# Moving bucket waits off the tensor engine in phase A, and prefetching the three phase C matrices into separate staging buffers with a reordered prologue

A Trainium2 kernel in raw Bass, reviewed for correctness before it was run.

## The reference

~~~python
import numpy as np
import jax
import jax.numpy as jnp
def _softmax(x, axis=-1):
    return jax.nn.softmax(x, axis=axis)
def _gelu(x):
    return jax.nn.gelu(x, approximate=True)
def _silu(x):
    return jax.nn.silu(x)
def _sigmoid(x):
    return jax.nn.sigmoid(x)
def _layernorm(x, axis=-1, eps=1e-05):
    m = jnp.mean(x, axis=axis, keepdims=True)
    v = jnp.var(x, axis=axis, keepdims=True)
    return (x - m) / jnp.sqrt(v + eps)
def _scatter_add(tgt, idx, src, axis=0):
    return tgt.at[idx].add(src)
def _segment_sum(src, seg, n):
    return jax.ops.segment_sum(src, seg, n)
kernel_name = 'mk_gnn_resnorm_d2_gnn_r8_bf14f5'
def setup_inputs(seed: int=0):
    np.random.seed(seed)
    _w = jnp.asarray
    def _rec_inputs():
        import jax
        import jax.numpy as jnp
        _gk = jax.random.key(seed)
        x = -6.415e-05 + 1 * jax.random.normal(jax.random.fold_in(_gk, 1), (1250, 512), jnp.float32)
        _s = jax.random.randint(jax.random.fold_in(_gk, 2), (10000,), 0, 1250, jnp.int32)
        _d = jax.random.randint(jax.random.fold_in(_gk, 3), (10000,), 0, 1250, jnp.int32)
        _loop = jnp.arange(1250, dtype=jnp.int32)
        src = jnp.concatenate([_s, _d, _loop])
        dst = jnp.concatenate([_d, _s, _loop])
        _o = jnp.argsort(dst, stable=True)
        src = src[_o]
        dst = dst[_o]
        edge_attr_4 = 0.000998654 + 0.999792 * jax.random.normal(jax.random.fold_in(_gk, 12), (21250, 4), jnp.float32)
        return (x, src, dst, edge_attr_4)
    x, src, dst, edge_attr_4 = _rec_inputs()
    def _L0_gnn_setup():
        import jax, jax.numpy as jnp
        import numpy as np
        N_NODES = 2500
        N_EDGES = 40000
        D = 512
        L = 3
        key = jax.random.key(seed)
        ks = jax.random.split(key, 6)
        x = jax.random.normal(ks[0], (N_NODES, D), dtype=jnp.float32)
        Ws_self = jax.random.normal(ks[1], (L, D, D), dtype=jnp.float32) * 0.05
        Ws_neigh = jax.random.normal(ks[2], (L, D, D), dtype=jnp.float32) * 0.05
        bs = jax.random.normal(ks[3], (L, D), dtype=jnp.float32) * 0.05
        src = jax.random.randint(ks[4], (N_EDGES,), 0, N_NODES, dtype=jnp.int64)
        dst = jax.random.randint(ks[5], (N_EDGES,), 0, N_NODES, dtype=jnp.int64)
        return {'x': x, 'Ws_self': Ws_self, 'Ws_neigh': Ws_neigh, 'bs': bs, 'src': src, 'dst': dst}
    _L0_gnn_all = _L0_gnn_setup()
    _L0_gnn_in = {k: v for k, v in _L0_gnn_all.items() if k in ('Ws_self', 'Ws_neigh', 'bs')}
    del _L0_gnn_all
    def _L1_gnn_setup():
        import jax, jax.numpy as jnp
        import numpy as np
        EPS = 1e-05
        def _ln(x, g, b):
            m = x.mean(-1, keepdims=True)
            v = ((x - m) ** 2).mean(-1, keepdims=True)
            return (x - m) / jnp.sqrt(v + EPS) * g + b
        def _mlp(x, W0, b0, W1, b1, g, b):
            h = jax.nn.silu(x @ W0 + b0)
            return _ln(h @ W1 + b1, g, b)
        NG, NM, E, D, H = (8192, 40962, 24576, 512, 512)
        key = jax.random.key(seed)
        ks = jax.random.split(key, 16)
        def lin(k, i, o):
            return (jax.random.normal(k, (i, o), jnp.float32) / np.sqrt(i)).astype(jnp.float32)
        inp = {'grid_nfeat': jax.random.normal(ks[0], (NG, D), jnp.float32), 'mesh_nfeat': jax.random.normal(ks[1], (NM, D), jnp.float32), 'edge_index': jax.random.randint(ks[2], (2, E), 0, NM), 'mesh2grid_efeat': jax.random.normal(ks[3], (E, 4), jnp.float32), 'emb_W0': lin(ks[4], 4, H), 'emb_b0': jnp.zeros(H, jnp.float32), 'emb_W1': lin(ks[5], H, D), 'emb_b1': jnp.zeros(D, jnp.float32), 'emb_g': jnp.ones(D, jnp.float32), 'emb_b': jnp.zeros(D, jnp.float32), 'edge_W0': lin(ks[6], 3 * D, H), 'edge_b0': jnp.zeros(H, jnp.float32), 'edge_W1': lin(ks[7], H, D), 'edge_b1': jnp.zeros(D, jnp.float32), 'edge_g': jnp.ones(D, jnp.float32), 'edge_beta': jnp.zeros(D, jnp.float32), 'node_W0': lin(ks[8], 2 * D, H), 'node_b0': jnp.zeros(H, jnp.float32), 'node_W1': lin(ks[9], H, D), 'node_b1': jnp.zeros(D, jnp.float32), 'node_g': jnp.ones(D, jnp.float32), 'node_beta': jnp.zeros(D, jnp.float32)}
        return inp
    _L1_gnn_all = _L1_gnn_setup()
    _L1_gnn_in = {k: v for k, v in _L1_gnn_all.items() if k in ('mesh_nfeat', 'emb_W0', 'emb_b0', 'emb_W1', 'emb_b1', 'emb_g', 'emb_b', 'edge_W0', 'edge_b0', 'edge_W1', 'edge_b1', 'edge_g', 'edge_beta', 'node_W0', 'node_b0', 'node_W1', 'node_b1', 'node_g', 'node_beta')}
    del _L1_gnn_all
    return {'x': x, 'src': src, 'dst': dst, 'edge_attr_4': edge_attr_4, 'L0_gnn_Ws_self': _L0_gnn_in['Ws_self'], 'L0_gnn_Ws_neigh': _L0_gnn_in['Ws_neigh'], 'L0_gnn_bs': _L0_gnn_in['bs'], 'L1_gnn_mesh_nfeat': _L1_gnn_in['mesh_nfeat'], 'L1_gnn_emb_W0': _L1_gnn_in['emb_W0'], 'L1_gnn_emb_b0': _L1_gnn_in['emb_b0'], 'L1_gnn_emb_W1': _L1_gnn_in['emb_W1'], 'L1_gnn_emb_b1': _L1_gnn_in['emb_b1'], 'L1_gnn_emb_g': _L1_gnn_in['emb_g'], 'L1_gnn_emb_b': _L1_gnn_in['emb_b'], 'L1_gnn_edge_W0': _L1_gnn_in['edge_W0'], 'L1_gnn_edge_b0': _L1_gnn_in['edge_b0'], 'L1_gnn_edge_W1': _L1_gnn_in['edge_W1'], 'L1_gnn_edge_b1': _L1_gnn_in['edge_b1'], 'L1_gnn_edge_g': _L1_gnn_in['edge_g'], 'L1_gnn_edge_beta': _L1_gnn_in['edge_beta'], 'L1_gnn_node_W0': _L1_gnn_in['node_W0'], 'L1_gnn_node_b0': _L1_gnn_in['node_b0'], 'L1_gnn_node_W1': _L1_gnn_in['node_W1'], 'L1_gnn_node_b1': _L1_gnn_in['node_b1'], 'L1_gnn_node_g': _L1_gnn_in['node_g'], 'L1_gnn_node_beta': _L1_gnn_in['node_beta']}
def reference(x, src, dst, edge_attr_4, L0_gnn_Ws_self, L0_gnn_Ws_neigh, L0_gnn_bs, L1_gnn_mesh_nfeat, L1_gnn_emb_W0, L1_gnn_emb_b0, L1_gnn_emb_W1, L1_gnn_emb_b1, L1_gnn_emb_g, L1_gnn_emb_b, L1_gnn_edge_W0, L1_gnn_edge_b0, L1_gnn_edge_W1, L1_gnn_edge_b1, L1_gnn_edge_g, L1_gnn_edge_beta, L1_gnn_node_W0, L1_gnn_node_b0, L1_gnn_node_W1, L1_gnn_node_b1, L1_gnn_node_g, L1_gnn_node_beta):
    import jax
    import jax.numpy as jnp
    def _L0_gnn_ref(x, Ws_self, Ws_neigh, bs, src, dst):
        import jax, jax.numpy as jnp
        import numpy as np
        N_NODES = 2500
        N_EDGES = 40000
        D = 512
        L = 3
        n = x.shape[0]
        deg = jax.ops.segment_sum(jnp.ones_like(dst, dtype=x.dtype), dst, num_segments=n)
        inv_deg = (1.0 / jnp.clip(deg, 1.0))[:, None]
        h = x
        n_layers = Ws_self.shape[0]
        for l in range(n_layers):
            neigh = jax.ops.segment_sum(h[src], dst, num_segments=n) * inv_deg
            h = h @ Ws_self[l] + neigh @ Ws_neigh[l] + bs[l]
            if l != n_layers - 1:
                h = jax.nn.relu(h)
        return h
    def _L1_gnn_ref(grid_nfeat, mesh_nfeat, edge_index, mesh2grid_efeat, emb_W0, emb_b0, emb_W1, emb_b1, emb_g, emb_b, edge_W0, edge_b0, edge_W1, edge_b1, edge_g, edge_beta, node_W0, node_b0, node_W1, node_b1, node_g, node_beta):
        import jax, jax.numpy as jnp
        import numpy as np
        EPS = 1e-05
        def _ln(x, g, b):
            m = x.mean(-1, keepdims=True)
            v = ((x - m) ** 2).mean(-1, keepdims=True)
            return (x - m) / jnp.sqrt(v + EPS) * g + b
        def _mlp(x, W0, b0, W1, b1, g, b):
            h = jax.nn.silu(x @ W0 + b0)
            return _ln(h @ W1 + b1, g, b)
        NG, NM, E, D, H = (8192, 40962, 24576, 512, 512)
        e = _mlp(mesh2grid_efeat, emb_W0, emb_b0, emb_W1, emb_b1, emb_g, emb_b)
        src = edge_index[0]
        dst = edge_index[1]
        e_in = jnp.concatenate([e, mesh_nfeat[src], grid_nfeat[dst]], axis=-1)
        e_new = _mlp(e_in, edge_W0, edge_b0, edge_W1, edge_b1, edge_g, edge_beta) + e
        agg = jax.ops.segment_sum(e_new, dst, num_segments=grid_nfeat.shape[0])
        n_in = jnp.concatenate([grid_nfeat, agg], axis=-1)
        n_new = _mlp(n_in, node_W0, node_b0, node_W1, node_b1, node_g, node_beta) + grid_nfeat
        return n_new
    edge_index = jnp.stack([src, dst])
    x = _layernorm(x + _L0_gnn_ref(x, L0_gnn_Ws_self, L0_gnn_Ws_neigh, L0_gnn_bs, src, dst), axis=-1)
    x = _layernorm(x + _L1_gnn_ref(x, L1_gnn_mesh_nfeat, edge_index, edge_attr_4, L1_gnn_emb_W0, L1_gnn_emb_b0, L1_gnn_emb_W1, L1_gnn_emb_b1, L1_gnn_emb_g, L1_gnn_emb_b, L1_gnn_edge_W0, L1_gnn_edge_b0, L1_gnn_edge_W1, L1_gnn_edge_b1, L1_gnn_edge_g, L1_gnn_edge_beta, L1_gnn_node_W0, L1_gnn_node_b0, L1_gnn_node_W1, L1_gnn_node_b1, L1_gnn_node_g, L1_gnn_node_beta), axis=-1)
    return x
_drawn_inputs = setup_inputs
def setup_inputs(seed=0):
    import zlib
    import numpy as np
    out = dict(_drawn_inputs(seed))
    spreads = {'L1_gnn_emb_b0': (0.0, 0.1),
     'L1_gnn_emb_b1': (0.0, 0.1),
     'L1_gnn_emb_g': (1.0, 0.2),
     'L1_gnn_emb_b': (0.0, 0.1),
     'L1_gnn_edge_b0': (0.0, 0.1),
     'L1_gnn_edge_b1': (0.0, 0.1),
     'L1_gnn_edge_g': (1.0, 0.2),
     'L1_gnn_edge_beta': (0.0, 0.1),
     'L1_gnn_node_b0': (0.0, 0.8),
     'L1_gnn_node_b1': (0.0, 0.8),
     'L1_gnn_node_g': (1.0, 0.2),
     'L1_gnn_node_beta': (0.0, 0.1)}
    factors = {}
    for name, (base, spread) in spreads.items():
        noise = np.random.default_rng([zlib.crc32(name.encode()), seed]).standard_normal(out[name].shape)
        drawn = base * np.exp(spread * noise) if base else spread * noise
        out[name] = jnp.asarray(drawn.astype(out[name].dtype))
    for name, factor in factors.items():
        out[name] = (out[name] * factor).astype(out[name].dtype)
    return out
~~~

## The kernel before

This version passed the check below.

Parts that the change does not touch are left out, as marked.

~~~python
from contextlib import ExitStack
import concourse.bass as bass
from concourse import mybir
F32 = mybir.dt.float32
F32R = mybir.dt.float32r
BF16 = mybir.dt.bfloat16
I32 = mybir.dt.int32
I16 = mybir.dt.int16
ALU = mybir.AluOpType
ACT = mybir.ActivationFunctionType
AX = mybir.AxisListType
ds = bass.ds
P = 128
N = 1250
E = 21250
D = 512
A4 = 4
KC = D // P
NB = 10
NPB = N // NB
EP, EC = 125, E // 125
TILES = (E + NB * P) // P
REC = 8
F_DST, F_SRC, F_DSTG, F_ATTR = 0, 1, 2, 3
STK = 32
EPS = 1e-5
SCAT = 17
GROUP = 4
GROUPS = TILES // GROUP
SQUARE_BLOCKS = (slice(0, 3), slice(1, 4), slice(2, 4), slice(0, 4, 3))
# ... lines 31 to 38 left out
class Chain:
    def __init__(self, engine, sem):
        self.engine, self.sem, self.n = engine, sem, 0
    def after(self, ins):
        self.n += 1
        ins.then_inc(self.sem, 1)
        self.engine.wait_ge(self.sem, self.n)
def rows(vector):
    return vector.rearrange("(a n) -> a n", a=1)
def columns(vector):
    return vector.rearrange("(k p) -> p k", p=P)
def chunked(matrix):
    return matrix.rearrange("(k p) n -> p k n", p=P)
def phase_a(nc, ctx, t, scratch, keep):
    def sb(name, shape, dt=F32):
        return ctx.enter_context(nc.sbuf_tensor("a_" + name, shape, dt))
    def sem(name):
        semaphores.append(nc.alloc_semaphore("a_" + name))
        return semaphores[-1]
    semaphores = []
    bank = [ctx.enter_context(nc.psum_tensor(f"a_bank{i}", [P, 512], F32)) for i in range(8)]
# ... lines 60 to 91 left out
    with ExitStack() as early:
        w1 = [early.enter_context(nc.sbuf_tensor(f"a_w1_{i}", [P, KC, D], F32)) for i in range(2)]
# ... lines 94 to 104 left out
        sem(n) for n in ("centred", "turned", "turned_out", "gains_ok", "bias_mm", "cols_ok"))
    job_mm, job_copied, job_out_ok, square_mm = (sem(n) for n in ("job_mm", "job_copied", "job_out_ok", "square_mm"))
    row_out_ok = sem("row_out_ok")
    job_out = [sem(f"job_out{i}") for i in range(2)]
    mesh_in = [sem(f"mesh_in{i}") for i in range(2)]
    mesh_stored = [sem(f"mesh_stored{i}") for i in range(2)]
    mesh_turned, mesh_t_ok, mesh_mm, mesh_ok = (sem(n) for n in ("mesh_turned", "mesh_t_ok", "mesh_mm", "mesh_ok"))
    hot_ok, count_mm, counts_out = sem("hot_ok"), sem("count_mm"), sem("counts_out")
    counts_copied, wiped = sem("counts_copied"), sem("wiped")
    matrices = [("square1", w1t[0], w1t[0]), ("fold_edge", w1gt[0], w0a), ("square2", w1t[1], w1t[1]),
                ("fold_node1", w1gt[0], wnb), ("fold_node2", w1gt[1], wnb)]
    vectors = [("lin1", cols[0][:, 0], w1t[0]), ("fold_edge_b", cols[0][:, 1], w0a), ("lin2", cols[1][:, 0], w1t[1]),
               ("edge_shift", cols[0][:, 2], w0a), ("node_r1", cols[0][:, 1], wnb),
               ("node_r2", cols[1][:, 1], wnb), ("node_count", shift_sum, wnb)]
    NJ = len(matrices) * KC
    ctx.callback(nc.all_engine_barrier)
    ctx.callback(lambda: nc.clear_and_free_semaphores(semaphores))
    block = ctx.enter_context(nc.Block())
    @block.sync
    def _(sp):
# ... lines 125 to 127 left out
        sp.wait_ge(dve_const, 3)
        sp.dma_start(scratch["records"].rearrange("(p t) f -> p (t f)", p=P), pads[:]).then_inc(pads_out, 16)
        sp.dma_start(w1[0][:], chunked(t["L1_gnn_emb_W1"])).then_inc(weights_in, 16)
        sp.dma_start(w1[1][:], chunked(t["L1_gnn_edge_W1"])).then_inc(weights_in, 16)
        sp.dma_start(w0a[:], chunked(t["L1_gnn_edge_W0"][0:D, :])).then_inc(weights_in, 16)
        sp.dma_start(w0b[:], chunked(t["L1_gnn_edge_W0"][D:2 * D, :])).then_inc(weights_in, 16)
        sp.dma_start(wnb[:], chunked(t["L1_gnn_node_W0"][D:2 * D, :])).then_inc(weights_in, 16)
        for i, names in enumerate((("emb_b1", "emb_g", "emb_b"), ("edge_b1", "edge_g", "edge_beta"))):
            for j, name in enumerate(names):
# ... lines 137 to 140 left out
        sp.dma_start(k["h"][:], t["x"].rearrange("(b p) d -> p b d", p=NPB)).then_inc(next_in, 16)
        sp.dma_start(k["w0"][:], chunked(t["L0_gnn_Ws_self"][0])).then_inc(next_in, 16)
        sp.dma_start(k["w1"][:], chunked(t["L0_gnn_Ws_neigh"][0])).then_inc(next_in, 16)
        for j in range(NJ):
            name, i = matrices[j // KC][0], j % KC
            sp.wait_ge(job_out_ok, j + 1)
            sp.dma_start(scratch[name][i * P:(i + 1) * P, :], jobs_out[j % 2][:]).then_inc(job_out[j % 2], 16)
        for r in range(len(vectors)):
            sp.wait_ge(row_out_ok, r + 1)
            sp.dma_start(rows(scratch[vectors[r][0]]), rows_out[r % 2][:]).then_inc(job_out[r % 2], 16)
        with sp.Fori(0, NB // 2 - 1) as i:
            for u in range(2):
                sp.wait_ge(mesh_turned, 2 * i + u + 1)
                sp.dma_start(mesh[u][:], t["L1_gnn_mesh_nfeat"][ds((2 * i + 2 + u) * NPB, NPB), :]).then_inc(mesh_in[u], 16)
            for u in range(2):
                sp.wait_ge(mesh_ok, 2 * i + u + 1)
                sp.dma_start(scratch["mesh_table"][ds((2 * i + u) * NPB, NPB), :], mesh_out[u][:]).then_inc(mesh_stored[u], 16)
        for u in range(2):
            n = NB - 2 + u
            sp.wait_ge(mesh_ok, n + 1)
            sp.dma_start(scratch["mesh_table"][n * NPB:(n + 1) * NPB, :], mesh_out[u][:]).then_inc(mesh_stored[u], 16)
        for u in range(2):
            sp.wait_ge(scattered[u], 16 * EC // 2)
        sp.dma_start(recs[:], scratch["records"].rearrange("(p t) f -> p t f", p=P)).then_inc(recs_in, 16)
        for u in range(2):
            sp.wait_ge(job_out[u], 16 * (NJ // 2) + 16 * ((len(vectors) + 1 - u) // 2))
            sp.wait_ge(mesh_stored[u], 16 * NB // 2)
        sp.wait_ge(next_in, 48)
    @block.gpsimd
    def _(pool):
        pool.iota(dst_grid[:], [[1, P]], base=0, channel_multiplier=0).then_inc(pool_const, 1)
        pool.iota(src_grid[:], [[NPB, NB], [1, P]], base=0, channel_multiplier=0).then_inc(pool_const, 1)
        pool.iota(tile_no[:], [[1, TILES + 1]], base=0, channel_multiplier=0,
                  allow_small_or_imprecise_dtypes=True).then_inc(pool_const, 1)
        pool.iota(k["grid"][:], [[1, P]], base=0, channel_multiplier=0,
                  allow_small_or_imprecise_dtypes=True).then_inc(pool_const, 1)
        pool.wait_ge(dve_const, 2)
        pool.affine_select(out=k["ident"][:], in_=k["ident"][:], compare_op=ALU.not_equal, fill=1.0, base=0,
                           pattern=[[-1, P]], channel_multiplier=1).then_inc(pool_const, 1)
        pool.affine_select(out=before[:], in_=before[:], compare_op=ALU.is_gt, fill=0.0, base=0,
                           pattern=[[1, P]], channel_multiplier=-1).then_inc(pool_const, 1)
        def stage(u, j, fixed):
            at = slice((2 * j + u) * SCAT, (2 * j + u + 1) * SCAT) if fixed else ds((2 * j + u) * SCAT, SCAT)
            if not fixed:
# ... lines 185 to 192 left out
                pool.indirect_dma_start(scratch["records"], bass.IndirectOffsetOnAxis(ap=stage_row[u][:, c:c + 1], axis=0),
                                        stage_rec[u][:, c, :], None).then_inc(scattered[u], 16)
        pool.wait_ge(pads_out, 16)
        pool.wait_ge(rows_ok, 1)
        for u in range(2):
            stage(u, 0, True)
        with pool.Fori(1, EC // (2 * SCAT)) as j:
            for u in range(2):
                stage(u, j, False)
    @block.vector
    def _(dve):
        chain = Chain(dve, dve_chain)
        dve.memset(k["ident"][:], 0.0).then_inc(dve_const, 1)
        dve.memset(before[:], 1.0).then_inc(dve_const, 1)
        chain.after(dve.memset(pads[:], 0.0))
        dve.memset(pads[:].rearrange("p (t f) -> p t f", f=REC)[:, :, F_DST:F_DST + 1], -1.0).then_inc(dve_const, 1)
        dve.memset(ones[:], 1.0).then_inc(dve_const, 1)
        dve.memset(ones16[:], 1.0).then_inc(dve_const, 1)
        dve.memset(zeros16[:], 0.0).then_inc(dve_const, 1)
# ... lines 212 to 268 left out
        dve.tensor_scalar(k["tile_bucket1"][:], tile_bucket[:, :TILES], 1.0, None, ALU.add)
        dve.tensor_copy(k["bucket_end"][:], ends_i[:]).then_inc(tables_ok, 1)
        dve.wait_ge(weights_in, 80)
        dve.wait_ge(vecs_in, 96)
# ... lines 273 to 297 left out
        dve.tensor_scalar(k["floor"][:], bank[3][:, 0:2], 1.0 / D, EPS, ALU.mult, ALU.add).then_inc(dve_const, 1)
        def mesh_copy(n, u, fixed):
            if not fixed:
                dve.wait_ge(mesh_stored[u], (n - u) * 8)
# ... lines 302 to 322 left out
    def _(act):
# ... lines 324 to 335 left out
        for r in range(len(vectors)):
            act.wait_ge(job_mm, NJ + r + 1)
            act.wait_ge(job_out[r % 2], 16 * (NJ // 2) + 16 * (r // 2))
            act.activation(rows_out[r % 2][:], bank[r % 2][0:1, :], ACT.Copy).then_inc(row_out_ok, 1)
        def mesh_copy(n, u, fixed):
            if not fixed:
                act.wait_ge(mesh_mm, n - 1)
            act.wait_ge(mesh_turned, n + 1)
            act.activation(mesh_t[u][:, :, 0:NPB],
                           bank[4 + u][:].rearrange("p (k n) -> p k n", k=KC)[:, :, 0:NPB], ACT.Copy).then_inc(mesh_t_ok, 1)
        for u in range(2):
            mesh_copy(u, u, True)
        with act.Fori(1, NB // 2) as i:
            for u in range(2):
                mesh_copy(2 * i + u, u, False)
        act.wait_ge(tables_ok, 1)
        for c in range(NB):
            if c < NB - 1:
                act.wait_ge(count_mm, act.value_load(k["bucket_end"][0:1, c:c + 1], min_val=1, max_val=TILES))
            else:
                act.wait_ge(count_mm, TILES)
            for b in range(3):
                lo, hi = b * 512, min((b + 1) * 512, NB * P)
                act.activation(k["adj"][:, c, lo:hi], bank[b][:, 0:hi - lo], ACT.Copy)
            act.activation(k["degree"][:, c:c + 1], bank[3][:, 0:1], ACT.Copy).then_inc(counts_copied, 1)
            if c < NB - 1:
                act.wait_ge(counts_copied, c + 1)
                for b in range(3):
                    act.activation(bank[b][:], zeros16[:], ACT.Copy)
                act.activation(bank[3][:, 0:2], zeros16[:, 0:2], ACT.Copy).then_inc(wiped, 1)
    @block.tensor
    def _(pe):
# ... lines 368 to 397 left out
        for r in range(len(vectors)):
# ... lines 399 to 405 left out
            last.then_inc(job_mm, 1)
        def turn(n, u, fixed):
            pe.wait_ge(mesh_in[u], 16 if fixed else (n - u) * 8 + 16)
            if not fixed:
                pe.wait_ge(mesh_t_ok, n - 1)
            for c in range(KC):
                last = pe.transpose(bank[4 + u][:, c * P:c * P + NPB], mesh[u][:, c * P:(c + 1) * P], k["ident"][0:NPB, 0:NPB])
            last.then_inc(mesh_turned, 1)
        def multiply(n, u, fixed):
            pe.wait_ge(mesh_t_ok, n + 1)
            if not fixed:
# ... lines 417 to 428 left out
            for u in range(2):
                multiply(2 * i + u, u, False)
        pe.wait_ge(dve_const, 7)
        pe.wait_ge(row_out_ok, len(vectors))
        pe.wait_ge(tables_ok, 1)
        for b in range(4):
            pe.matmul(bank[b][:], zeros16[:, 0:P], zeros16[:], start=True, stop=False, skip_group_check=True)
        def count(n, u, fixed):
            pe.wait_ge(hot_ok, n + 1)
            pe.wait_ge(wiped, pe.value_load(bucket_no[:, n:n + 1] if fixed else bucket_no[:, ds(n, 1)],
                                            min_val=1, max_val=NB))
            for s in range(NB):
                pe.matmul(bank[s // 4][:, (s % 4) * P:(s % 4 + 1) * P], hot_src[u][:, s * P:(s + 1) * P], hot_dst[u][:],
                          start=False, stop=False, skip_group_check=True)
            pe.matmul(bank[3][:, 0:2], hot_dst[u][:], ones16[:], start=False, stop=False,
                      skip_group_check=True).then_inc(count_mm, 1)
        bucket_no = k["tile_bucket1"][0:1, :]
        pe.sem_inc(wiped, 1)
        for u in range(GROUP):
            count(u, u, True)
        with pe.Fori(1, GROUPS) as i:
            for u in range(GROUP):
                count(GROUP * i + u, u, False)
def need(engine, sem, value):
    if not isinstance(value, int) or value > 0:
        engine.wait_ge(sem, value)
def pairs(engine, body):
    body(0)
    with engine.Fori(1, NB // 2 - 1) as i:
# ... lines 458 to 463 left out
LAYERS = 3
EXACT = 4096
def phase_b(nc, ctx, t, scratch, keep):
    def sb(name, shape, dt=F32):
        return ctx.enter_context(nc.sbuf_tensor("b_" + name, shape, dt))
    def sem(name):
        return ctx.enter_context(nc.semaphore("b_" + name))
    bank = [ctx.enter_context(nc.psum_tensor(f"b_bank{i}", [P, 512], F32)) for i in range(8)]
# ... lines 472 to 506 left out
    PASSES = LAYERS + 1
# ... lines 508 to 513 left out
    def _(sp):
        for q in range(PASSES):
            if q:
                sp.wait_ge(w_split, q)
                for i in range(2):
                    sp.dma_start(w[i][:], chunked(weights[q][i])).then_inc(w_in, 16)
            if q < LAYERS:
                if q:
# ... lines 522 to 525 left out
        sp.dma_start(bias[1][:], rows(t["L1_gnn_edge_b0"]).broadcast_to([NPB, D])).then_inc(bias_in, 16)
        sp.dma_start(bias2[:], rows(scratch["edge_shift"]).broadcast_to([NPB, D])).then_inc(bias_in, 16)
        def residual(i):
            for u in range(2):
# ... lines 530 to 532 left out
            for u in range(2):
                n = 2 * i + u
                sp.wait_ge(h_ok, NB * (LAYERS - 1) + n + 1)
                sp.dma_start(node_rows(scratch["x1"], n), tile_of(h, n)).then_inc(x1_stored[u], 16)
        pairs(sp, residual)
        def results(i):
            for u in range(2):
                n = 2 * i + u
                sp.wait_ge(u_lo_ok, NB * LAYERS + n + 1)
                sp.dma_start(node_rows(scratch["node_own"], n), out[u][:, 0, :]).then_inc(stored[u], 16)
                sp.dma_start(node_rows(scratch["dst_table"], n), out[u][:, 1, :]).then_inc(stored[u], 16)
        pairs(sp, results)
        for u in range(2):
# ... lines 546 to 655 left out
    def _(act):
# ... lines 657 to 674 left out
        for q in range(PASSES):
            def evacuate(i, q=q):
                for u in range(2):
# ... lines 678 to 683 left out
                    if q < LAYERS:
                        act.wait_ge(prod_mm, g + 1)
                        act.activation(tile_of(u_hi, n), neigh_bank[u][0:NPB, :], ACT.Copy).then_inc(u_hi_ok, 1)
            pairs(act, evacuate)
            if q == LAYERS:
# ... lines 689 to 757 left out
def phase_c(nc, ctx, t, scratch, keep):
    def sb(name, shape, dt=F32):
        return ctx.enter_context(nc.sbuf_tensor("c_" + name, shape, dt))
    def sem(name):
        return ctx.enter_context(nc.semaphore("c_" + name))
    def psum(name, width=512):
        return ctx.enter_context(nc.psum_tensor("c_" + name, [P, 512], F32))
# ... lines 765 to 777 left out
    at_nodes = [sb(f"at_nodes{i}", [P, 2], I32) for i in range(4)]
    node_at = sb("node_at", [P, TILES, 2], I32)
    dst_in = sb("dst_in", [P, TILES])
    from_src = [sb(f"from_src{i}", [P, D]) for i in range(4)]
    from_dst = [sb(f"from_dst{i}", [P, D]) for i in range(4)]
    pt_f = [sb(f"pt_f{i}", [P, KC, P]) for i in range(2)]
    pt_hi = [sb(f"pt_hi{i}", [P, KC, P], F32R) for i in range(2)]
    pt_lo = [sb(f"pt_lo{i}", [P, KC, P], F32R) for i in range(2)]
    p = [sb(f"p{i}", [P, D]) for i in range(2)]
    h = [sb(f"h{i}", [P, D]) for i in range(2)]
    ht_hi = [sb(f"ht_hi{i}", [P, KC, P], F32R) for i in range(2)]
    ht_lo = [sb(f"ht_lo{i}", [P, KC, P], F32R) for i in range(2)]
    hot = [sb(f"hot{i}", [P, P], F32R) for i in range(4)]
    var = [sb(f"var{i}", [P, 4]) for i in range(4)]
    dev = [sb(f"dev{i}", [P, 4]) for i in range(4)]
    with ExitStack() as early:
        def sb_early(name, shape, dt=F32):
            return early.enter_context(nc.sbuf_tensor("c_" + name, shape, dt))
        staging = sb_early("staging", [P, KC, D])
        w0_f, w0_hi, w0_lo = sb_early("w0_f", [A4 + 1, D]), sb_early("w0_hi", [A4 + 1, D], F32R), sb_early("w0_lo", [A4 + 1, D], F32R)
    rp_hi = [sb(f"rp_hi{i}", [P, D], F32R) for i in range(4)]
    rp_lo = [sb(f"rp_lo{i}", [P, D], F32R) for i in range(4)]
    rh_hi = [sb(f"rh_hi{i}", [P, D], F32R) for i in range(2)]
    rh_lo = [sb(f"rh_lo{i}", [P, D], F32R) for i in range(2)]
    k = keep
    mat_in, small_in, split_ok, mat_hi_ok = sem("mat_in"), sem("small_in"), sem("split_ok"), sem("mat_hi_ok")
    opened = sem("opened")
    rows_split, placed, set_up, tick, w0_zero = sem("rows_split"), sem("placed"), sem("set_up"), sem("tick"), sem("w0_zero")
    attr_hi_ok, stack_ok, stack_turned, attr_t_ok = (sem(n) for n in ("attr_hi_ok", "stack_ok", "stack_turned", "attr_t_ok"))
    pt_mm, p_mm, pt_hi_ok, pt_f_ok, p_ok, pt_lo_ok = (sem(n) for n in ("pt_mm", "p_mm", "pt_hi_ok", "pt_f_ok", "p_ok", "pt_lo_ok"))
    var1_mm, var1_ok, bound1_ok, dev1_ok = (sem(n) for n in ("var1_mm", "var1_ok", "bound1_ok", "dev1_ok"))
    at_ok, added_ok, edge_mm, z_ok, h_ok = (sem(n) for n in ("at_ok", "added_ok", "edge_mm", "z_ok", "h_ok"))
    bias_in = sem("bias_in")
    var1_set, edge_set, var2_set = sem("var1_set"), sem("edge_set"), sem("var2_set")
    src_in = [sem(f"src_in{i}") for i in range(4)]
# ... lines 813 to 816 left out
    sums_mm, sums_read, sums_left = sem("sums_mm"), sem("sums_read"), sem("sums_left")
    def steps(engine, step):
        for u in range(GROUP):
            step(0, u)
# ... lines 821 to 825 left out
    def at(tensor, n, width=1):
        return tensor[:, n:n + width] if isinstance(n, int) else tensor[:, ds(n, width)]
    def exists(n):
        return not isinstance(n, int) or 0 <= n < TILES
    block = ctx.enter_context(nc.Block())
    @block.sync
    def _(sp):
        sp.dma_start(w0_f[0:A4, :], t["L1_gnn_emb_W0"]).then_inc(small_in, 16)
        sp.dma_start(w0_f[A4:A4 + 1, :], rows(t["L1_gnn_emb_b0"])).then_inc(small_in, 16)
        for i, name in enumerate(biases):
            sp.dma_start(bias[:, i, :], rows(scratch[name]).broadcast_to([P, D])).then_inc(bias_in, 16)
        sp.dma_start(staging[:], chunked(scratch[mats[0]])).then_inc(mat_in, 16)
        sp.wait_ge(rows_split, 2)
        sp.wait_ge(w0_zero, 1)
        for j in range(GROUP):
            base = STK * j
            sp.dma_start(w0[base:base + 5, :].bitcast(F32), w0_hi[:].bitcast(F32)).then_inc(placed, 16)
            sp.dma_start(w0[base + 5:base + 10, :].bitcast(F32), w0_lo[:].bitcast(F32)).then_inc(placed, 16)
            sp.dma_start(w0[base + 10:base + 14, :].bitcast(F32), w0_hi[0:A4, :].bitcast(F32)).then_inc(placed, 16)
        for i in (1, 2):
            sp.wait_ge(split_ok, i)
            sp.dma_start(staging[:], chunked(scratch[mats[i]])).then_inc(mat_in, 16)
    @block.gpsimd
    def _(pool):
        def build_stack(g):
            rec = k["recs"][:, g * GROUP:(g + 1) * GROUP, :] if isinstance(g, int) else k["recs"][:, ds(g * GROUP, GROUP), :]
            attr = rec[:, :, F_ATTR:F_ATTR + A4]
            if not isinstance(g, int) or g:
                pool.wait_ge(stack_turned, g)
                pool.sem_inc(tick, 1)
            pool.tensor_copy(attr_hi[:], attr).then_inc(attr_hi_ok, 1)
# ... lines 857 to 859 left out
            pool.tensor_copy(stack[:, :, 5:5 + A4], attr_hi[:].bitcast(F32))
            pool.tensor_tensor(stack[:, :, 10:10 + A4], attr, attr_hi[:].bitcast(F32), ALU.subtract).then_inc(stack_ok, 1)
        def gather(n, u):
            if not isinstance(n, int) or n >= 4:
                pool.wait_ge(h_ok, n - 3)
                pool.sem_inc(tick, 1)
            pool.tensor_copy(at_nodes[u][:], node_at[:, n, :] if isinstance(n, int)
                             else node_at[:, ds(n, 1), :].rearrange("p a b -> p (a b)")).then_inc(at_ok, 1)
            pool.wait_ge(at_ok, n + 1)
            pool.sem_inc(tick, 1)
# ... lines 870 to 897 left out
        steps(pool, step)
        pool.wait_ge(bound2_ok, TILES)
        pool.tensor_tensor(dev[3][:, 1:2], var[3][:, 3:4], k["half"][:], ALU.pow).then_inc(dev2_ok, 1)
    @block.vector
    def _(dve):
# ... lines 903 to 907 left out
            dve.memset(dev[u][:, 2:3], 1.0)
            dve.memset(dev[u][:, 3:4], 0.0)
        dve.memset(zeros16[:], 0.0)
        dve.memset(w0[:].bitcast(F32), 0.0).then_inc(w0_zero, 1)
        dve.wait_ge(w0_zero, 1)
        dve.memset(stack[:, :, A4:A4 + 1], 1.0)
        dve.memset(stack[:, :, 2 * A4 + 1:2 * A4 + 2], 1.0).then_inc(set_up, 1)
        dve.wait_ge(rows_split, 1)
        dve.tensor_tensor(w0_lo[:], w0_f[:], w0_hi[:].bitcast(F32), ALU.subtract).then_inc(rows_split, 1)
        for i in range(3):
            dve.wait_ge(mat_hi_ok, i + 1)
            dve.tensor_tensor(m_lo[i][:], staging[:], m_hi[i][:].bitcast(F32), ALU.subtract).then_inc(split_ok, 1)
        def low_p(n, u):
            dve.wait_ge(pt_f_ok, n + 1)
            need(dve, edge_mm, n - 1)
            dve.tensor_tensor(pt_lo[u % 2][:], pt_f[u % 2][:], pt_hi[u % 2][:].bitcast(F32), ALU.subtract).then_inc(pt_lo_ok, 1)
        def low_rh(n, u):
            dve.wait_ge(rh_hi_ok, n + 1)
            need(dve, sums_mm, n - 1)
            dve.scalar_tensor_tensor(out=rh_lo[u % 2][:], in0=h[u % 2][:], scalar=dev[u][:, 1:2], in1=rh_hi[u % 2][:].bitcast(F32),
                                     op0=ALU.mult, op1=ALU.subtract).then_inc(rh_lo_ok, 1)
            dve.tensor_scalar(hot[u][:], k["grid"][:], at(dst_in, n), None, ALU.is_equal).then_inc(hot_ok, 1)
        def leave(n):
# ... lines 931 to 948 left out
        def low_ht(n, u):
            dve.wait_ge(ht_hi_ok, n + 1)
            need(dve, var2_mm, n - 1)
            dve.tensor_tensor(ht_lo[u % 2][:], turn_bank[:].rearrange("p (k n) -> p k n", k=KC), ht_hi[u % 2][:].bitcast(F32),
                              ALU.subtract).then_inc(ht_lo_ok, 1)
        def step(i, u):
            n = GROUP * i + u
# ... lines 956 to 970 left out
            dve.scalar_tensor_tensor(out=rp_lo[u][:], in0=p[u % 2][:], scalar=dev[u][:, 0:1], in1=rp_hi[u][:].bitcast(F32),
                                     op0=ALU.mult, op1=ALU.subtract).then_inc(rp_lo_ok, 1)
            dve.wait_ge(edge_mm, n + 1)
            dve.wait_ge(added_ok, n + 1)
            dve.scalar_tensor_tensor(out=from_src[u][:], in0=edge_bank[:], scalar=dev[u][:, 0:1], in1=from_src[u][:],
                                     op0=ALU.mult, op1=ALU.add).then_inc(z_ok, 1)
            if exists(n - 1):
                variance2(n - 1, (u - 1) % 4)
        low_p(0, 0)
        steps(dve, step)
        last = TILES - 1
        low_ht(last, 3)
        leave(last - 2)
        low_rh(last - 1, 2)
        variance2(last, 3)
        leave(last - 1)
        low_rh(last, 3)
        leave(last)
    @block.scalar
    def _(act):
        act.wait_ge(small_in, 32)
        act.activation(w0_hi[:], w0_f[:], ACT.Copy).then_inc(rows_split, 1)
        for i in range(3):
            act.wait_ge(mat_in, 16 * (i + 1))
            act.activation(m_hi[i][:], staging[:], ACT.Copy).then_inc(mat_hi_ok, 1)
        def turn_out(g):
            act.wait_ge(stack_turned, g + 1)
            act.activation(attr_t[:], turn_bank[:, 0:P], ACT.Copy).then_inc(attr_t_ok, 1)
        def hidden(n, u):
            act.wait_ge(pt_mm, n + 1)
            need(act, pt_lo_ok, n - 1)
            need(act, edge_mm, n - 1)
            act.activation(pt_hi[u % 2][:], feat_bank[:].rearrange("p (k n) -> p k n", k=KC), ACT.Silu).then_inc(pt_hi_ok, 1)
            act.activation(pt_f[u % 2][:], feat_bank[:].rearrange("p (k n) -> p k n", k=KC), ACT.Silu).then_inc(pt_f_ok, 1)
        def hidden_rows(n, u):
            act.wait_ge(p_mm, n + 1)
            need(act, rp_lo_ok, n - 1)
            act.activation(p[u % 2][:], feat_bank[:], ACT.Silu).then_inc(p_ok, 1)
        def high_rh(n, u):
            act.wait_ge(dev2_ok, n + 1)
            need(act, sums_mm, n - 1)
            act.activation(rh_hi[u % 2][:], h[u % 2][:], ACT.Copy, scale=dev[u][:, 1:2]).then_inc(rh_hi_ok, 1)
        def high_ht(n, u):
            act.wait_ge(h_turned, n + 1)
            need(act, var2_mm, n - 1)
            act.activation(ht_hi[u % 2][:], turn_bank[:].rearrange("p (k n) -> p k n", k=KC), ACT.Copy).then_inc(ht_hi_ok, 1)
        def bias_into(bank, m, bank_set):
            act.activation(bank[:], bias[:, m, :], ACT.Copy).then_inc(bank_set, 1)
        def step(i, u):
            n = GROUP * i + u
# ... lines 1021 to 1036 left out
            act.wait_ge(dev1_ok, n + 1)
            need(act, sums_mm, n - 3)
            act.activation(rp_hi[u][:], p[u % 2][:], ACT.Copy, scale=dev[u][:, 0:1]).then_inc(rp_hi_ok, 1)
            act.wait_ge(z_ok, n + 1)
            need(act, rh_lo_ok, n - 1)
            need(act, h_turned, n - 1)
            act.activation(h[u % 2][:], from_src[u][:], ACT.Silu).then_inc(h_ok, 1)
            if exists(n + 1):
                bias_into(edge_bank, 1, edge_set)
        act.wait_ge(bias_in, 48)
        act.wait_ge(opened, 1)
        bias_into(var1_bank, 0, var1_set)
        bias_into(edge_bank, 1, edge_set)
        turn_out(0)
        hidden(0, 0)
        hidden_rows(0, 0)
        steps(act, step)
        last = TILES - 1
        act.wait_ge(var2_ok, last)
        bias_into(var2_bank, 2, var2_set)
        high_ht(last, 3)
        high_rh(last - 1, 2)
        high_rh(last, 3)
    @block.tensor
    def _(pe):
# ... lines 1062 to 1089 left out
        def variance2(n, u):
            pe.wait_ge(ht_lo_ok, n + 1)
            pe.wait_ge(var2_set, n + 1)
            square(var2_bank, (ht_hi[u % 2], ht_lo[u % 2]), 2).then_inc(var2_mm, 1)
        def sums(n, u):
            pe.wait_ge(rp_lo_ok, n + 1)
            pe.wait_ge(hot_ok, n + 1)
            pe.wait_ge(sums_left, pe.value_load(at(k["tile_bucket1"][0:1, :], n), min_val=1, max_val=NB))
            for bank, part in ((sum_p_bank, rp_hi[u]), (sum_p_bank, rp_lo[u]), (sum_h_bank, rh_hi[u % 2]), (sum_h_bank, rh_lo[u % 2])):
                pe.matmul(bank[:], hot[u][:], part[:], start=False, stop=False, skip_group_check=True)
            pe.matmul(sum_r_bank[:, 0:4], hot[u][:].bitcast(F32), dev[u][:], start=False, stop=False,
                      skip_group_check=True).then_inc(sums_mm, 1)
        def step(i, u):
            n = GROUP * i + u
            if u == GROUP - 1 and exists(n + 1):
                pe.wait_ge(attr_t_ok, i + 2)
            if exists(n + 1):
                features(n + 1, (u + 1) % 4)
            pe.wait_ge(pt_lo_ok, n + 1)
            pe.wait_ge(var1_set, n + 1)
            square(var1_bank, (pt_hi[u % 2], pt_lo[u % 2]), 0).then_inc(var1_mm, 1)
            if exists(n + 1):
                feature_rows(n + 1, (u + 1) % 4)
            if exists(n - 1):
                turn_h(n - 1, (u - 1) % 4)
            pe.wait_ge(edge_set, n + 1)
            for c in range(KC):
                left = (pt_hi[u % 2][:, c, :], pt_lo[u % 2][:, c, :])
                pe.matmul(edge_bank[:], left[0], m_hi[1][:, c, :], start=False, stop=False, skip_group_check=True)
                pe.matmul(edge_bank[:], left[0], m_lo[1][:, c, :], start=False, stop=False, skip_group_check=True)
                last = pe.matmul(edge_bank[:], left[1], m_hi[1][:, c, :], start=False, stop=(c == KC - 1), skip_group_check=True)
            last.then_inc(edge_mm, 1)
            if exists(n - 1):
                variance2(n - 1, (u - 1) % 4)
            if u == GROUP - 2 and exists(n + 2):
                turn_stack(i + 1)
# ... lines 1126 to 1128 left out
        for bank in (sum_p_bank, sum_h_bank, sum_r_bank, var1_bank, edge_bank, var2_bank):
            last = pe.matmul(bank[:], zeros16[:, 0:P], zeros16[:], start=True, stop=False, skip_group_check=True)
        last.then_inc(opened, 1)
        pe.sem_inc(sums_left, 1)
        pe.wait_ge(placed, 16 * 3 * GROUP)
        turn_stack(0)
        pe.wait_ge(attr_t_ok, 1)
        features(0, 0)
        feature_rows(0, 0)
        pe.wait_ge(split_ok, 3)
        steps(pe, step)
        last = TILES - 1
        turn_h(last, 3)
        sums(last - 1, 2)
        variance2(last, 3)
        sums(last, 3)
def phase_d(nc, ctx, t, scratch, keep, out_dram):
    def sb(name, shape, dt=F32):
        return ctx.enter_context(nc.sbuf_tensor("d_" + name, shape, dt))
    def sem(name):
        return ctx.enter_context(nc.semaphore("d_" + name))
    def psum(name):
        return ctx.enter_context(nc.psum_tensor("d_" + name, [P, 512], F32))
# ... lines 1152 to 1178 left out
    STEPS = 11
# ... lines 1180 to 1183 left out
    def _(sp):
        for i, m in enumerate(mats):
            sp.dma_start(m_f[i][:], chunked(m)).then_inc(mat_in, 16)
        sp.wait_ge(zeroed, 1)
        for i, name in enumerate(("node_r1", "node_r2", "node_count")):
            sp.dma_start(row_fold[i:i + 1, :], rows(scratch[name])).then_inc(row_in, 16)
        for to, name in ((b1, "node_b1"), (gain, "node_g"), (shift, "node_beta")):
            sp.dma_start(to[:], rows(t["L1_gnn_" + name]).broadcast_to([NPB, D])).then_inc(row_in, 16)
        def tiles(i):
            for u in range(2):
                n = 2 * i + u
                need(sp, final_ok, n - 1)
                sp.dma_start(own[u][:], node_rows(scratch["node_own"], n)).then_inc(tile_in[u], 16)
                sp.dma_start(x1[u][:], node_rows(scratch["x1"], n)).then_inc(tile_in[u], 16)
            for u in range(2):
                n = 2 * i + u
# ... lines 1200 to 1215 left out
    def _(dve):
        for i in range(3):
            dve.wait_ge(mat_hi_ok, i + 1)
            dve.tensor_tensor(m_lo[i][:], m_f[i][:], m_hi[i][:].bitcast(F32), ALU.subtract).then_inc(mat_ok, 1)
        def low_sums(n):
            need(dve, hidden_mm, n)
            dve.wait_ge(r_turned, n + 1)
            dve.tensor_copy(r_t[:], small_bank[0:4, 0:NPB]).then_inc(r_t_ok, 1)
            for j in range(2):
                dve.wait_ge(s_hi_ok, 2 * n + j + 1)
                dve.tensor_tensor(s_lo[j][:, :, 0:NPB], spread(turn_bank[j]), s_hi[j][:, :, 0:NPB].bitcast(F32),
                                  ALU.subtract).then_inc(s_lo_ok, 1)
        def tiles(i):
            for u in range(2):
# ... lines 1230 to 1236 left out
                dve.tensor_tensor(nt_lo[:, :, 0:NPB], spread(hturn_bank), nt_hi[:, :, 0:NPB].bitcast(F32),
                                  ALU.subtract).then_inc(nt_lo_ok, 1)
                at = [0]
                def done(ins):
# ... lines 1241 to 1341 left out
SCRATCH = {"records": (P * TILES, REC), "mesh_table": (N, D), "dst_table": (N, D), "x1": (N, D), "node_own": (N, D),
# ... lines 1343 to 1345 left out
KEEP = {"ident": ([P, P], F32), "grid": ([P, P], F32), "half": ([P, 1], F32), "zeros": ([P, 16], F32),
# ... lines 1347 to 1349 left out
KEEP_AB = {"adj": ([P, NB, NB * P], I16), "degree": ([P, NB], F32), "h": ([NPB, NB, D], F32),
           "w0": ([P, KC, D], F32), "w1": ([P, KC, D], F32)}
KEEP_CD = {"sum_p": ([P, NB, D], F32), "sum_h": ([P, NB, D], F32), "sum_r": ([P, NB, 4], F32)}
def build(nc, t, outs):
    with ExitStack() as whole:
        scratch = {n: nc.dram_tensor("s_" + n, list(s), F32, kind="Internal").ap() for n, s in SCRATCH.items()}
        keep = {n: whole.enter_context(nc.sbuf_tensor("k_" + n, s, d)) for n, (s, d) in KEEP.items()}
        with ExitStack() as both:
            keep.update({n: both.enter_context(nc.sbuf_tensor("k_" + n, s, d)) for n, (s, d) in KEEP_AB.items()})
# ... lines 1359 to 1361 left out
        keep.update({n: whole.enter_context(nc.sbuf_tensor("k_" + n, s, d)) for n, (s, d) in KEEP_CD.items()})
# ... lines 1363 to 1366 left out
_OUTS = [((N, D), "float32")]
def kernel(**inputs):
# ... lines 1369 to 1374 left out
    for name, a in inputs.items():
        a = _np.ascontiguousarray(a)
        arrays[f"in_{name}_dram"] = a
        tensors[name] = nc.dram_tensor(f"in_{name}_dram", a.shape, _mybir.dt.from_np(a.dtype), kind="ExternalInput").ap()
    for i, (shape, dtype) in enumerate(_OUTS):
        dt = _mybir.dt.from_np(_np.dtype(dtype))
        outs.append(nc.dram_tensor(f"out_{i}_dram", shape, dt, kind="ExternalOutput").ap())
# ... lines 1382 to 1386 left out
~~~

## The change

In phase A the tensor engine no longer loads a bucket number from SBUF for every tile. The sync and gpsimd queues, idle by then, read `tile_bucket1` for the even and odd tiles, wait on `wiped`, and step one `gate` semaphore each, on which the tensor engine waits with a value computed from the tile number. In phase C the three matrices get a staging buffer and a semaphore each, so their loads no longer wait for one another's split, and the first tile's features are computed before the matrices are split. `h`, `ht_hi` and `ht_lo` move behind the early scope so that the larger staging reuses their space.

~~~diff
--- before.py
+++ after.py
@@ -110,8 +110,14 @@
     mesh_stored = [sem(f"mesh_stored{i}") for i in range(2)]
     mesh_turned, mesh_t_ok, mesh_mm, mesh_ok = (sem(n) for n in ("mesh_turned", "mesh_t_ok", "mesh_mm", "mesh_ok"))
     hot_ok, count_mm, counts_out = sem("hot_ok"), sem("count_mm"), sem("counts_out")
     counts_copied, wiped = sem("counts_copied"), sem("wiped")
+    gate = [sem(f"gate{i}") for i in range(2)]
+    def open_gates(engine, u):
+        engine.wait_ge(tables_ok, 1)
+        with engine.Fori(0, TILES // 2) as i:
+            engine.wait_ge(wiped, engine.value_load(k["tile_bucket1"][0:1, ds(2 * i + u, 1)], min_val=1, max_val=NB))
+            engine.sem_inc(gate[u], 1)
     matrices = [("square1", w1t[0], w1t[0]), ("fold_edge", w1gt[0], w0a), ("square2", w1t[1], w1t[1]),
                 ("fold_node1", w1gt[0], wnb), ("fold_node2", w1gt[1], wnb)]
     vectors = [("lin1", cols[0][:, 0], w1t[0]), ("fold_edge_b", cols[0][:, 1], w0a), ("lin2", cols[1][:, 0], w1t[1]),
                ("edge_shift", cols[0][:, 2], w0a), ("node_r1", cols[0][:, 1], wnb),
@@ -165,8 +171,9 @@
         for u in range(2):
             sp.wait_ge(job_out[u], 16 * (NJ // 2) + 16 * ((len(vectors) + 1 - u) // 2))
             sp.wait_ge(mesh_stored[u], 16 * NB // 2)
         sp.wait_ge(next_in, 48)
+        open_gates(sp, 0)
     @block.gpsimd
     def _(pool):
         pool.iota(dst_grid[:], [[1, P]], base=0, channel_multiplier=0).then_inc(pool_const, 1)
         pool.iota(src_grid[:], [[NPB, NB], [1, P]], base=0, channel_multiplier=0).then_inc(pool_const, 1)
@@ -198,8 +205,9 @@
             stage(u, 0, True)
         with pool.Fori(1, EC // (2 * SCAT)) as j:
             for u in range(2):
                 stage(u, j, False)
+        open_gates(pool, 1)
     @block.vector
     def _(dve):
         chain = Chain(dve, dve_chain)
         dve.memset(k["ident"][:], 0.0).then_inc(dve_const, 1)
@@ -434,16 +442,14 @@
         for b in range(4):
             pe.matmul(bank[b][:], zeros16[:, 0:P], zeros16[:], start=True, stop=False, skip_group_check=True)
         def count(n, u, fixed):
             pe.wait_ge(hot_ok, n + 1)
-            pe.wait_ge(wiped, pe.value_load(bucket_no[:, n:n + 1] if fixed else bucket_no[:, ds(n, 1)],
-                                            min_val=1, max_val=NB))
+            pe.wait_ge(gate[u % 2], n // 2 + 1 if fixed else (n - u % 2 + 2) // 2)
             for s in range(NB):
                 pe.matmul(bank[s // 4][:, (s % 4) * P:(s % 4 + 1) * P], hot_src[u][:, s * P:(s + 1) * P], hot_dst[u][:],
                           start=False, stop=False, skip_group_check=True)
             pe.matmul(bank[3][:, 0:2], hot_dst[u][:], ones16[:], start=False, stop=False,
                       skip_group_check=True).then_inc(count_mm, 1)
-        bucket_no = k["tile_bucket1"][0:1, :]
         pe.sem_inc(wiped, 1)
         for u in range(GROUP):
             count(u, u, True)
         with pe.Fori(1, GROUPS) as i:
@@ -783,25 +789,26 @@
     pt_f = [sb(f"pt_f{i}", [P, KC, P]) for i in range(2)]
     pt_hi = [sb(f"pt_hi{i}", [P, KC, P], F32R) for i in range(2)]
     pt_lo = [sb(f"pt_lo{i}", [P, KC, P], F32R) for i in range(2)]
     p = [sb(f"p{i}", [P, D]) for i in range(2)]
-    h = [sb(f"h{i}", [P, D]) for i in range(2)]
-    ht_hi = [sb(f"ht_hi{i}", [P, KC, P], F32R) for i in range(2)]
-    ht_lo = [sb(f"ht_lo{i}", [P, KC, P], F32R) for i in range(2)]
     hot = [sb(f"hot{i}", [P, P], F32R) for i in range(4)]
     var = [sb(f"var{i}", [P, 4]) for i in range(4)]
     dev = [sb(f"dev{i}", [P, 4]) for i in range(4)]
     with ExitStack() as early:
         def sb_early(name, shape, dt=F32):
             return early.enter_context(nc.sbuf_tensor("c_" + name, shape, dt))
-        staging = sb_early("staging", [P, KC, D])
+        staging = [sb_early(f"staging{i}", [P, KC, D]) for i in range(3)]
         w0_f, w0_hi, w0_lo = sb_early("w0_f", [A4 + 1, D]), sb_early("w0_hi", [A4 + 1, D], F32R), sb_early("w0_lo", [A4 + 1, D], F32R)
+    h = [sb(f"h{i}", [P, D]) for i in range(2)]
+    ht_hi = [sb(f"ht_hi{i}", [P, KC, P], F32R) for i in range(2)]
+    ht_lo = [sb(f"ht_lo{i}", [P, KC, P], F32R) for i in range(2)]
     rp_hi = [sb(f"rp_hi{i}", [P, D], F32R) for i in range(4)]
     rp_lo = [sb(f"rp_lo{i}", [P, D], F32R) for i in range(4)]
     rh_hi = [sb(f"rh_hi{i}", [P, D], F32R) for i in range(2)]
     rh_lo = [sb(f"rh_lo{i}", [P, D], F32R) for i in range(2)]
     k = keep
-    mat_in, small_in, split_ok, mat_hi_ok = sem("mat_in"), sem("small_in"), sem("split_ok"), sem("mat_hi_ok")
+    mat_in = [sem(f"mat_in{i}") for i in range(3)]
+    small_in, split_ok, mat_hi_ok = sem("small_in"), sem("split_ok"), sem("mat_hi_ok")
     opened = sem("opened")
     rows_split, placed, set_up, tick, w0_zero = sem("rows_split"), sem("placed"), sem("set_up"), sem("tick"), sem("w0_zero")
     attr_hi_ok, stack_ok, stack_turned, attr_t_ok = (sem(n) for n in ("attr_hi_ok", "stack_ok", "stack_turned", "attr_t_ok"))
     pt_mm, p_mm, pt_hi_ok, pt_f_ok, p_ok, pt_lo_ok = (sem(n) for n in ("pt_mm", "p_mm", "pt_hi_ok", "pt_f_ok", "p_ok", "pt_lo_ok"))
@@ -831,21 +838,20 @@
     @block.sync
     def _(sp):
         sp.dma_start(w0_f[0:A4, :], t["L1_gnn_emb_W0"]).then_inc(small_in, 16)
         sp.dma_start(w0_f[A4:A4 + 1, :], rows(t["L1_gnn_emb_b0"])).then_inc(small_in, 16)
+        sp.dma_start(staging[0][:], chunked(scratch[mats[0]])).then_inc(mat_in[0], 16)
         for i, name in enumerate(biases):
             sp.dma_start(bias[:, i, :], rows(scratch[name]).broadcast_to([P, D])).then_inc(bias_in, 16)
-        sp.dma_start(staging[:], chunked(scratch[mats[0]])).then_inc(mat_in, 16)
         sp.wait_ge(rows_split, 2)
         sp.wait_ge(w0_zero, 1)
         for j in range(GROUP):
             base = STK * j
             sp.dma_start(w0[base:base + 5, :].bitcast(F32), w0_hi[:].bitcast(F32)).then_inc(placed, 16)
             sp.dma_start(w0[base + 5:base + 10, :].bitcast(F32), w0_lo[:].bitcast(F32)).then_inc(placed, 16)
             sp.dma_start(w0[base + 10:base + 14, :].bitcast(F32), w0_hi[0:A4, :].bitcast(F32)).then_inc(placed, 16)
         for i in (1, 2):
-            sp.wait_ge(split_ok, i)
-            sp.dma_start(staging[:], chunked(scratch[mats[i]])).then_inc(mat_in, 16)
+            sp.dma_start(staging[i][:], chunked(scratch[mats[i]])).then_inc(mat_in[i], 16)
     @block.gpsimd
     def _(pool):
         def build_stack(g):
             rec = k["recs"][:, g * GROUP:(g + 1) * GROUP, :] if isinstance(g, int) else k["recs"][:, ds(g * GROUP, GROUP), :]
@@ -913,11 +919,11 @@
         dve.memset(stack[:, :, A4:A4 + 1], 1.0)
         dve.memset(stack[:, :, 2 * A4 + 1:2 * A4 + 2], 1.0).then_inc(set_up, 1)
         dve.wait_ge(rows_split, 1)
         dve.tensor_tensor(w0_lo[:], w0_f[:], w0_hi[:].bitcast(F32), ALU.subtract).then_inc(rows_split, 1)
-        for i in range(3):
+        def split(i):
             dve.wait_ge(mat_hi_ok, i + 1)
-            dve.tensor_tensor(m_lo[i][:], staging[:], m_hi[i][:].bitcast(F32), ALU.subtract).then_inc(split_ok, 1)
+            dve.tensor_tensor(m_lo[i][:], staging[i][:], m_hi[i][:].bitcast(F32), ALU.subtract).then_inc(split_ok, 1)
         def low_p(n, u):
             dve.wait_ge(pt_f_ok, n + 1)
             need(dve, edge_mm, n - 1)
             dve.tensor_tensor(pt_lo[u % 2][:], pt_f[u % 2][:], pt_hi[u % 2][:].bitcast(F32), ALU.subtract).then_inc(pt_lo_ok, 1)
@@ -976,8 +982,10 @@
                                      op0=ALU.mult, op1=ALU.add).then_inc(z_ok, 1)
             if exists(n - 1):
                 variance2(n - 1, (u - 1) % 4)
         low_p(0, 0)
+        for i in range(3):
+            split(i)
         steps(dve, step)
         last = TILES - 1
         low_ht(last, 3)
         leave(last - 2)
@@ -989,11 +997,8 @@
     @block.scalar
     def _(act):
         act.wait_ge(small_in, 32)
         act.activation(w0_hi[:], w0_f[:], ACT.Copy).then_inc(rows_split, 1)
-        for i in range(3):
-            act.wait_ge(mat_in, 16 * (i + 1))
-            act.activation(m_hi[i][:], staging[:], ACT.Copy).then_inc(mat_hi_ok, 1)
         def turn_out(g):
             act.wait_ge(stack_turned, g + 1)
             act.activation(attr_t[:], turn_bank[:, 0:P], ACT.Copy).then_inc(attr_t_ok, 1)
         def hidden(n, u):
@@ -1042,15 +1047,18 @@
             need(act, h_turned, n - 1)
             act.activation(h[u % 2][:], from_src[u][:], ACT.Silu).then_inc(h_ok, 1)
             if exists(n + 1):
                 bias_into(edge_bank, 1, edge_set)
+        turn_out(0)
+        hidden(0, 0)
+        hidden_rows(0, 0)
         act.wait_ge(bias_in, 48)
         act.wait_ge(opened, 1)
         bias_into(var1_bank, 0, var1_set)
         bias_into(edge_bank, 1, edge_set)
-        turn_out(0)
-        hidden(0, 0)
-        hidden_rows(0, 0)
+        for i in range(3):
+            act.wait_ge(mat_in[i], 16)
+            act.activation(m_hi[i][:], staging[i][:], ACT.Copy).then_inc(mat_hi_ok, 1)
         steps(act, step)
         last = TILES - 1
         act.wait_ge(var2_ok, last)
         bias_into(var2_bank, 2, var2_set)
@@ -1104,16 +1112,20 @@
             if u == GROUP - 1 and exists(n + 1):
                 pe.wait_ge(attr_t_ok, i + 2)
             if exists(n + 1):
                 features(n + 1, (u + 1) % 4)
+            if isinstance(n, int) and n == 0:
+                pe.wait_ge(split_ok, 1)
             pe.wait_ge(pt_lo_ok, n + 1)
             pe.wait_ge(var1_set, n + 1)
             square(var1_bank, (pt_hi[u % 2], pt_lo[u % 2]), 0).then_inc(var1_mm, 1)
             if exists(n + 1):
                 feature_rows(n + 1, (u + 1) % 4)
             if exists(n - 1):
                 turn_h(n - 1, (u - 1) % 4)
             pe.wait_ge(edge_set, n + 1)
+            if isinstance(n, int) and n == 0:
+                pe.wait_ge(split_ok, 3)
             for c in range(KC):
                 left = (pt_hi[u % 2][:, c, :], pt_lo[u % 2][:, c, :])
                 pe.matmul(edge_bank[:], left[0], m_hi[1][:, c, :], start=False, stop=False, skip_group_check=True)
                 pe.matmul(edge_bank[:], left[0], m_lo[1][:, c, :], start=False, stop=False, skip_group_check=True)
@@ -1134,9 +1146,8 @@
         turn_stack(0)
         pe.wait_ge(attr_t_ok, 1)
         features(0, 0)
         feature_rows(0, 0)
-        pe.wait_ge(split_ok, 3)
         steps(pe, step)
         last = TILES - 1
         turn_h(last, 3)
         sums(last - 1, 2)
~~~

## The check

The check is the build for the chip, then a run in the instruction-level simulator with its race detector on. The run must end, and the outputs must be finite and agree with the reference within bounds. The ways it can end:

A. it passes
B. a data race: two accesses to the same memory (SBUF, PSUM or DRAM) that nothing orders, a PSUM bank conflict among them
C. a semaphore race: a wait that different increments can meet, or an increment or clear that is not ordered with a wait and can change what the wait sees
D. deadlock or hang: instructions wait on each other for ever, whether the build finds the cycle, the simulator stops, or the run times out
E. NaN or inf turns up in an output or on the way
F. wrong values: finite, but they differ from the reference by more than the check allows
G. a read of memory that was never written or still holds another tile's data, or an access out of bounds
H. the build refuses the kernel: no space, an operand or instruction that the hardware rules do not allow, or a check of the builder such as low-precision accumulation
I. the chip stops the program with an error

## The review, before the run

**Gate counts, phase A.** `TILES` = 22530 // 128 = 176 and `GROUPS` = 44. `open_gates` runs 88 trips per engine and reads column `2 * i + u`, at most 175, which is in bounds. The fixed waits give 1, 1, 2, 2 for n = 0..3. The looped form `(n - u % 2 + 2) // 2` gives 3, 3, 4, 4 for n = 4..7 and 88, 88 for n = 174, 175. Each gate has one incrementing engine, and its last increment is waited for.

**Order of bank reuse.** ACT zeroes the banks and increments `wiped`. SP or Pool waits for the tile's bucket, then runs `engine.sem_inc(gate[u], 1)`, and PE waits on that gate before its matmuls. The PSUM page forbids two engines on one bank and quadrant at once. This chain keeps them apart as the direct wait did, because bucket numbers do not fall with n.

**`wiped` increments.** One comes from `pe.sem_inc(wiped, 1)` and nine from ACT, giving 10 = `NB`. ACT's first follows `count_mm`, which follows PE's own, so no wait can be met by a different increment.

**Deadlock, phase A.** SP reaches `open_gates` after `scattered`, `job_out`, `mesh_stored` and `next_in`; Pool reaches it after its staging loops. The visible sources of these waits all precede the counting. `tile_bucket1` is covered by `tables_ok` on both queues. The gates come from `sem()`, so they are in the cleared list.

**Space, phase C.** The early scope is now 3×8 + 3×2 = 30 KiB per partition. The tensors placed over it are h 4, ht 8, rp 16 and rh 8, or 36 KiB. The peak is unchanged.

**Overlays, assuming stack order.**
- `h` and `ht_hi` lie on staging0. ACT writes `h` after `z_ok`, which DVE raises after all three splits.
- `ht_lo` and the first two `rp_hi` lie on staging1. This is the tightest case: PE now waits only for `split_ok` 1 before `var1_mm`, so PE no longer orders `split(1)` before the `rp_hi[0]` write. ACT waits on `dev1_ok`, which follows `bound1_ok`. That should be a DVE increment inside `steps`, as the visible second-variance tail suggests, and is therefore after the splits. The producing lines are not shown.
- `rp_lo[0]` lies on staging2. DVE's write should follow its own read through the same `bound1_ok` and `dev1_ok` link, and ACT's read is covered by `mat_hi_ok` 3.
- `rp_lo[2]`, `rp_lo[3]` and `rh_hi[0]` lie on the w0 temporaries. The placing DMAs are finished by PE's `placed` wait of 192, before any feature exists.

**Staging loads.** Three can be in flight, each with its own `mat_in[i]`. The DMA page's warning about two transfers sharing one semaphore does not bite.

**Matrix readiness.** `square(var1_bank, ..., 0)` needs matrix 0 and waits for `split_ok` 1. The edge product needs matrix 1 and waits for 3. `variance2` comes in later steps. The guard `isinstance(n, int) and n == 0` fires in the unrolled first group.

**Deadlock, phase C.** ACT runs `turn_out(0)`, `hidden(0, 0)` and `hidden_rows(0, 0)` first. These need only PE's prologue, which needs `placed`, which needs `rows_split` 2 and `w0_zero`. All precede the splits. DVE's `low_p(0, 0)` needs `pt_f_ok` 1, already produced. SP no longer waits for `split_ok`. PE's first `split_ok` wait needs ACT's copies, which need only DMAs, `bias_in` and `opened`.

**PSUM seeds.** ACT writes `var1_bank` and `edge_bank` after `opened`, and PE waits on `var1_set` and `edge_set`. Neither bank is touched by the moved prologue.

**Numerics.** The arithmetic and the accumulation order are unchanged.

**Least trust.** The `//` in the looped gate wait acts on a loop expression. The older visible waits halve by multiplying, as in `(n - u) * 8`. The dividend 4i + u − u%2 + 2 is always even, so an exact division suffices, but a builder without that operator would refuse it. Second is the unshown link from the splits to `dev1_ok`.

Chances: A 77%, B 6%, C 3%, D 4%, E 1%, F 2%, G 1%, H 5%, I 1%.

Forecast: A

## The result

The version passed the check.

## Which parts matter

Each of these was run through the same check:

- the change without its part at lines 796 to 837 (from `staging = sb_early("staging", [P, KC, D])`) of the kernel before: was refused by the build ("AssertionError: in_.size() = 262144, out.size() = 2048 in_.shape = (128, 4, 512), out.shape = (4, 512) /   line 1389, in kernel: build(nc, tensors, outs) /   line 1371, in build: phase_c(nc, ctx, t, scratch, keep)")

## Why

The full change passed. The points below come from reading the code. The one run with a part left out bears only on how the staging buffers are declared.

**Phase A gates.** `open_gates(sp, 0)` and `open_gates(pool, 1)` each run 176 // 2 = 88 trips and increment only their own `gate[u]`. PE waits for 1, 1, 2, 2 at tiles 0 to 3. In the loop, `(n - u % 2 + 2) // 2` gives 3, 3, 4, 4 for tiles 4 to 7 and 88, 88 for tiles 174 and 175. Increments and waits agree to the last one.

The bucket test itself is unchanged. It now runs on SP or Pool, which pass it on with `engine.sem_inc(gate[u], 1)` only after `wiped` is high enough. ACT's zeroing of the banks therefore still precedes PE's next matmuls on them. A gate value one too low would let PE pass before its own tile's bucket test. One too high would hang PE, at the latest at tiles 174 and 175, where it would wait for an 89th increment that never comes. Neither slip was run.

**Matrix readiness in phase C.** DVE runs `low_p(0, 0)` before its three splits, so `pt_lo_ok` reaching 1 says nothing about the matrices. ACT calls `bias_into` before copying the matrices, so `var1_set` and `edge_set` say nothing either. Of the waits shown, only the two new PE waits cover the first tile: `pe.wait_ge(split_ok, 1)` before matrix 0 is used and `pe.wait_ge(split_ok, 3)` before matrix 1 is used. Both come from the step whose `n` is the integer 0, and every later use follows them in PE's order. Without the second wait, nothing visible would order the writes of `m_hi[1]` and `m_lo[1]` before the edge matmuls. That was not run.

**No cycle in the prologue.** ACT now reaches its matrix copies only after `turn_out(0)`, `hidden(0, 0)` and `hidden_rows(0, 0)`. Those need PE's `features(0, 0)` and `feature_rows(0, 0)`, which stand before the first `split_ok` wait. Had a `split_ok` wait been placed ahead of `features(0, 0)`, PE would wait for DVE's splits. DVE would wait for ACT, and ACT would wait for `pt_mm`, which stands behind PE's wait. That was not run.

**Shared space.** In declaration order, `h` and `ht_hi` cover the 8 KiB of staging 0. `ht_lo`, `rp_hi[0]` and `rp_hi[1]` cover staging 1. `rp_hi[2]`, `rp_hi[3]`, `rp_lo[0]` and `rp_lo[1]` cover staging 2. ACT writes `h[0]` only after `act.wait_ge(z_ok, n + 1)`, and DVE raises `z_ok` after all its splits. Every ACT write after that wait in step 0 inherits the order.

The exception is `rp_hi[0]`, which ACT writes earlier in step 0 behind `act.wait_ge(dev1_ok, n + 1)`. The lines that produce `dev1_ok` are left out. The pass with the race detector on agrees with an order there, but the text does not show it.

**The run with a part left out.** Without the part at lines 796 to 837, `staging` stays one tensor and the first load stays `staging[:]`. The kept loop over `(1, 2)` still writes `staging[i][:]`, and indexing one tensor drops its partition dimension. That fits the refusal: `in_.shape = (128, 4, 512), out.shape = (4, 512)`. It shows that declaration and uses depend on each other. It does not test the orders, the gates or the overlay.

## On a chip

The simulator pass says nothing about whether the shorter prologue or the offloaded waits gain time on a chip; nothing shown measures it. According to the Trainium skill, "PSUM — Partial Sum Buffer", two engines on one bank and quadrant at once raise an error on silicon, so the chain from `wiped` through `gate` to PE has to hold there at any timing; the code keeps the order it had before, with ACT's increment of `wiped` attached to the last zeroing activation and SP or Pool forwarding it only after waiting for it.

## The review in hindsight

The forecast was right. What decided it was the count of the gate values against 88 increments per engine, together with tracing the two `split_ok` waits and the ACT prologue for a cycle. The doubt placed first, the `//` on a loop expression, is closed by the pass: the builder accepted it.

The overlay list is incomplete. It says "`rp_lo[0]` lies on staging2" and leaves out `rp_hi[2]`, `rp_hi[3]` and `rp_lo[1]`, although its own sizes put them there. The two `rp_hi` buffers are the more interesting ones, because ACT writes them. They are safe because ACT has already passed its first `z_ok` wait by then, a wait the review names only for `h`.

The review rightly picked `rp_hi[0]` as the tightest case. Its link from the splits to `dev1_ok` stayed an inference, and was said to be one.

## What to carry to other kernels

When one buffer becomes a list, change its declaration and every use together: here, leaving the declaration behind made the build refuse a load whose destination had lost its partition dimension. When such buffers are loaded at the same time and waited for one by one, give each load its own semaphore, because increments of several DMAs in flight can together satisfy a wait meant for one of them.
